# Initial semaphore credits for the recurrent loop, split between the GpSimd prologue and the Vector set-up

A Trainium2 kernel in raw Bass, reviewed for correctness before it was run.

## The reference

~~~python
import numpy as np
import jax
import jax.numpy as jnp
def _softmax(x, axis=-1):
    return jax.nn.softmax(x, axis=axis)
def _gelu(x):
    return jax.nn.gelu(x, approximate=True)
def _silu(x):
    return jax.nn.silu(x)
def _sigmoid(x):
    return jax.nn.sigmoid(x)
def _layernorm(x, axis=-1, eps=1e-05):
    m = jnp.mean(x, axis=axis, keepdims=True)
    v = jnp.var(x, axis=axis, keepdims=True)
    return (x - m) / jnp.sqrt(v + eps)
def _scatter_add(tgt, idx, src, axis=0):
    return tgt.at[idx].add(src)
def _segment_sum(src, seg, n):
    return jax.ops.segment_sum(src, seg, n)
kernel_name = 'mk_gnn_ffn_d1_gnn_r8_6375b1'
def setup_inputs(seed: int=0):
    np.random.seed(seed)
    _w = jnp.asarray
    def _rec_inputs():
        import jax
        import jax.numpy as jnp
        _gk = jax.random.key(seed)
        x = 7.22e-05 + 1 * jax.random.normal(jax.random.fold_in(_gk, 1), (1250, 512), jnp.float32)
        _s = jax.random.randint(jax.random.fold_in(_gk, 2), (10000,), 0, 1250, jnp.int32)
        _d = jax.random.randint(jax.random.fold_in(_gk, 3), (10000,), 0, 1250, jnp.int32)
        _loop = jnp.arange(1250, dtype=jnp.int32)
        src = jnp.concatenate([_s, _d, _loop])
        dst = jnp.concatenate([_d, _s, _loop])
        _o = jnp.argsort(dst, stable=True)
        src = src[_o]
        dst = dst[_o]
        edge_weight = jax.random.uniform(jax.random.fold_in(_gk, 12), (21250,), jnp.float32, 0.0, 0.999994)
        return (x, src, dst, edge_weight)
    x, src, dst, edge_weight = _rec_inputs()
    def _L0_gnn_setup():
        import jax, jax.numpy as jnp
        import numpy as np
        N = 2048
        D = 512
        NNZ = 20480
        NUM_ITERS = 10
        key = jax.random.key(seed)
        k1, k2, k3, k4 = jax.random.split(key, 4)
        x = jax.random.normal(k1, (N, D), dtype=jnp.float32)
        edge_val = jax.random.uniform(k2, (NNZ,), dtype=jnp.float32)
        edge_row = jnp.sort(jax.random.randint(k3, (NNZ,), 0, N, dtype=jnp.int32))
        edge_col = jax.random.randint(k4, (NNZ,), 0, N, dtype=jnp.int32)
        alpha = jnp.zeros((1,), dtype=jnp.float32)
        beta = jnp.zeros((1,), dtype=jnp.float32)
        sigma = jnp.ones((1,), dtype=jnp.float32)
        return {'x': x, 'alpha': alpha, 'beta': beta, 'sigma': sigma, 'edge_val': edge_val, 'edge_row': edge_row, 'edge_col': edge_col, 'num_iters': NUM_ITERS}
    _L0_gnn_all = _L0_gnn_setup()
    _L0_gnn_in = {k: v for k, v in _L0_gnn_all.items() if k in ('alpha', 'beta', 'sigma')}
    del _L0_gnn_all
    def _L0_ffn_setup():
        import jax, jax.numpy as jnp
        import numpy as np
        B, T, I, H, S = (64, 128, 512, 512, 4)
        def _lstm_activate(gates, c):
            i, f, g, o = jnp.split(gates, 4, axis=-1)
            c_new = jax.nn.sigmoid(f) * c + jax.nn.sigmoid(i) * jnp.tanh(g)
            h_new = jax.nn.sigmoid(o) * jnp.tanh(c_new)
            return (h_new, c_new)
        key = jax.random.key(seed)
        ks = jax.random.split(key, 7)
        sc_i = 1.0 / np.sqrt(I)
        sc_h = 1.0 / np.sqrt(H)
        x = jax.random.normal(ks[0], (B, T, I), jnp.float32)
        W_ih = jax.random.normal(ks[1], (S, 4 * H, I), jnp.float32) * sc_i
        W_hh = jax.random.normal(ks[2], (S, 4 * H, H), jnp.float32) * sc_h
        b_ih = jax.random.normal(ks[3], (S, 4 * H), jnp.float32) * sc_h
        b_hh = jax.random.normal(ks[4], (S, 4 * H), jnp.float32) * sc_h
        W_sel = jax.random.normal(ks[5], (S, 2 * H + I), jnp.float32) * sc_h
        b_sel = jax.random.normal(ks[6], (S,), jnp.float32) * sc_h
        return {'x': x, 'W_ih': W_ih, 'W_hh': W_hh, 'b_ih': b_ih, 'b_hh': b_hh, 'W_sel': W_sel, 'b_sel': b_sel}
    _L0_ffn_all = _L0_ffn_setup()
    _L0_ffn_in = {k: v for k, v in _L0_ffn_all.items() if k in ('W_ih', 'W_hh', 'b_ih', 'b_hh', 'W_sel', 'b_sel')}
    del _L0_ffn_all
    return {'x': x, 'src': src, 'dst': dst, 'edge_weight': edge_weight, 'L0_gnn_alpha': _L0_gnn_in['alpha'], 'L0_gnn_beta': _L0_gnn_in['beta'], 'L0_gnn_sigma': _L0_gnn_in['sigma'], 'L0_ffn_W_ih': _L0_ffn_in['W_ih'], 'L0_ffn_W_hh': _L0_ffn_in['W_hh'], 'L0_ffn_b_ih': _L0_ffn_in['b_ih'], 'L0_ffn_b_hh': _L0_ffn_in['b_hh'], 'L0_ffn_W_sel': _L0_ffn_in['W_sel'], 'L0_ffn_b_sel': _L0_ffn_in['b_sel']}
def reference(x, src, dst, edge_weight, L0_gnn_alpha, L0_gnn_beta, L0_gnn_sigma, L0_ffn_W_ih, L0_ffn_W_hh, L0_ffn_b_ih, L0_ffn_b_hh, L0_ffn_W_sel, L0_ffn_b_sel):
    import jax
    import jax.numpy as jnp
    def _L0_gnn_ref(x, alpha, beta, sigma, edge_val, edge_row, edge_col, num_iters):
        import jax, jax.numpy as jnp
        import numpy as np
        N = 2048
        D = 512
        NNZ = 20480
        NUM_ITERS = 10
        n = x.shape[0]
        xn = x * jax.lax.rsqrt(jnp.maximum(jnp.sum(x * x, axis=1, keepdims=True), 1e-12))
        sim_e = jnp.sum(xn[edge_row] * xn[edge_col], axis=-1)
        sim_e = jnp.where(edge_row == edge_col, 0.0, sim_e)
        s = jnp.exp(sigma[0])
        sigma_sq = 2.0 * s * s
        sim_e = jnp.exp(sim_e / (2.0 * sigma_sq))
        sup = edge_val * sim_e
        normalize = jax.ops.segment_sum(sup, edge_row, num_segments=n)
        a = jnp.exp(alpha[0])
        b = jnp.exp(beta[0])
        denom = b + normalize[:, None] * a + a
        def step(out, _):
            Ax = jax.ops.segment_sum(sup[:, None] * out[edge_col], edge_row, num_segments=n)
            out = (x * b + (Ax + out) * a) / denom
            return (out, None)
        out, _ = jax.lax.scan(step, x, None, length=num_iters)
        return out
    def _L0_ffn_ref(x, W_ih, W_hh, b_ih, b_hh, W_sel, b_sel):
        import jax, jax.numpy as jnp
        import numpy as np
        B, T, I, H, S = (64, 128, 512, 512, 4)
        def _lstm_activate(gates, c):
            i, f, g, o = jnp.split(gates, 4, axis=-1)
            c_new = jax.nn.sigmoid(f) * c + jax.nn.sigmoid(i) * jnp.tanh(g)
            h_new = jax.nn.sigmoid(o) * jnp.tanh(c_new)
            return (h_new, c_new)
        Bx, Tx, Ix = x.shape
        Sx, fourH, _ = W_ih.shape
        Hx = fourH // 4
        c0 = jnp.zeros((Bx, Hx), x.dtype)
        g0 = x[:, 0] @ W_ih[0].T + b_ih[0] + b_hh[0]
        h, c = _lstm_activate(g0, c0)
        def step(carry, x_t):
            h, c = carry
            sel_in = jnp.concatenate([h, c, x_t], axis=-1)
            logits = sel_in @ W_sel.T + b_sel
            onehot = jax.nn.one_hot(jnp.argmax(logits, axis=-1), Sx, dtype=x_t.dtype)
            g_all = jnp.einsum('bi,sgi->bsg', x_t, W_ih) + jnp.einsum('bh,sgh->bsg', h, W_hh) + b_ih + b_hh
            g = jnp.einsum('bsg,bs->bg', g_all, onehot)
            h2, c2 = _lstm_activate(g, c)
            return ((h2, c2), h2)
        xs = jnp.swapaxes(x[:, 1:], 0, 1)
        (_, _), hs = jax.lax.scan(step, (h, c), xs)
        outputs = jnp.concatenate([h[:, None], jnp.swapaxes(hs, 0, 1)], axis=1)
        return outputs
    x = x + _L0_gnn_ref(_layernorm(x, axis=-1), L0_gnn_alpha, L0_gnn_beta, L0_gnn_sigma, edge_weight, src, dst, 10)
    x = x + _L0_ffn_ref(_layernorm(x, axis=-1)[None], L0_ffn_W_ih, L0_ffn_W_hh, L0_ffn_b_ih, L0_ffn_b_hh, L0_ffn_W_sel, L0_ffn_b_sel)[0]
    return x
_drawn_inputs = setup_inputs
def setup_inputs(seed=0):
    import zlib
    import numpy as np
    out = dict(_drawn_inputs(seed))
    spreads = {}
    factors = {}
    for name, (base, spread) in spreads.items():
        noise = np.random.default_rng([zlib.crc32(name.encode()), seed]).standard_normal(out[name].shape)
        drawn = base * np.exp(spread * noise) if base else spread * noise
        out[name] = jnp.asarray(drawn.astype(out[name].dtype))
    for name, factor in factors.items():
        out[name] = (out[name] * factor).astype(out[name].dtype)
    return out
~~~

## The kernel before

This version passed the check below.

Parts that the change does not touch are left out, as marked.

~~~python
import concourse.bass as bass
from concourse import mybir
from contextlib import ExitStack
def gnn_then_selected_lstm(
    nc: bass.Bass,
    x: bass.AP,
    src_main: bass.AP,
    src_tail: bass.AP,
    dst_main: bass.AP,
    dst_tail: bass.AP,
    ew_main: bass.AP,
    ew_tail: bass.AP,
    scalars: bass.AP,
    w_ih: bass.AP,
    w_hh: bass.AP,
    b_ih: bass.AP,
    b_hh: bass.AP,
    w_sel_state: bass.AP,
    w_sel_x: bass.AP,
    out: bass.AP,
):
    f32, f16, i32, u32 = mybir.dt.float32, mybir.dt.float16, mybir.dt.int32, mybir.dt.uint32
    ALU, ACT, AX = mybir.AluOpType, mybir.ActivationFunctionType, mybir.AxisListType
    P = 128
    N, D = x.shape
    RT = -(-N // P)
    NP = RT * P
    LAST = N - (RT - 1) * P
    KC = D // P
    S = w_sel_x.shape[2]
    G = 4
    SUB = D // P
    EC = src_main.shape[1]
    ET = src_tail.shape[0]
    NQ = 4
    ECP = -(-(EC + 1) // NQ) * NQ
    NN = NP * NP
    CW = NN // P + 1
    ITERS = 10
    ZC = -(-CW // 4)
    ZEROS = [(z, min(ZC, CW - z)) for z in range(0, CW, ZC)]
    COLS = [(c, min(512, NP - c)) for c in range(0, NP, 512)]
    TB = 64
    BLOCKS = -(-N // TB)
    UNITS = S * 4 * 4
    SG = S * G
    AHEAD = (BLOCKS - 1) * TB
    EPS = 1e-5
    SET = 126
    A, B = 11, 13
    MS, OS = 15, 11
    GATE_SCALE = float(2 ** (A + B + 1))
    PIECES = ((0, 2 * P, 0), (2 * P, P, 3 * P), (3 * P, P, 2 * P))
    WB = 4
    WIT = S * KC * 2 // WB
    adj = [nc.dram_tensor(f"adjacency_{b}", (P * CW,), f32, kind="Internal").ap() for b in range(2)]
    pick_dram = nc.dram_tensor("guessed_sets", (NP,), i32, kind="Internal").ap()
    x1_dram = nc.dram_tensor("x1_rows", (NP, D), f32, kind="Internal").ap()
    ctx = ExitStack()
    with ctx:
        def sb(name, shape, dt, where=ctx):
            return where.enter_context(nc.sbuf_tensor(name, shape, dt))
        def sem(name):
            return ctx.enter_context(nc.semaphore(name))
# ... lines 65 to 86 left out
        with ExitStack() as graph:
            sim = sb("sim", [P, 2, NP], f32, graph)
            X = sb("X", [P, RT, D], f32, graph)
# ... lines 90 to 118 left out
        XB = adj_words[:, 0:RT * D].rearrange("p (t d) -> p t d", t=RT)
        T = adj_words[:, RT * D:2 * RT * D].rearrange("p (t d) -> p t d", t=RT)
        inv_b = sim[:, 0, :]
        adiag = [one[:, q, :] for one, part in ((kdiag, range(NQ)), (same, range(NQ)), (junk, range(2, NQ))) for q in part]
        wring = sb("wring", [P, SUB, KC, P], f32)
        WH = sb("WH", [P, S * KC, 2, 4, D], f16)
# ... lines 125 to 151 left out
        ps = ctx.enter_context(nc.psum_tensor("ps", [P, 8, 512], f32))
# ... lines 153 to 219 left out
        unit_mm = sem("unit_mm")
        unit_out = sem("unit_out")
        rows_in = sem("rows_in")
        hist_free = sem("hist_free")
        h_ready = sem("h_ready")
        owsel_ready = sem("owsel_ready")
        lx_set = sem("lx_set")
        logits_mm = sem("logits_mm")
# ... lines 228 to 232 left out
        pick_seen = sem("pick_seen")
        guess_mm = sem("guess_mm")
        settled = sem("settled")
        ogate_mm = sem("ogate_mm")
        oturned = sem("oturned")
        osum_ready = sem("osum_ready")
        otan_ready = sem("otan_ready")
        turned = sem("turned")
        gx_set = sem("gx_set")
        gates_ready = sem("gates_ready")
        acts_ready = sem("acts_ready")
        cprod_ready = sem("cprod_ready")
        osig_ready = sem("osig_ready")
        c_ready = sem("c_ready")
        tanc_ready = sem("tanc_ready")
        h_full = sem("h_full")
        h_high = sem("h_high")
        x1_back = [sem(f"x1_back{b}") for b in range(2)]
        out_mm = sem("out_mm")
        out_sum = sem("out_sum")
        out_done = [sem(f"out_done{b}") for b in range(2)]
        EIT = ECP // NQ
        NCH = len(COLS)
        TQ = [(q, min(4, RT - q)) for q in range(0, RT, 4)]
        NTQ = KC * len(TQ)
        EARLY = 8
        block = ctx.enter_context(nc.Block())
        @block.sync
        def _(sp):
            sp.wait_ge(zero_set, 1)
            sp.dma_start(X[:, 0:RT - 1, :], x[0:(RT - 1) * P, :].rearrange("(t p) d -> p t d", p=P)).then_inc(x_in, 16)
            sp.dma_start(X[0:LAST, RT - 1, :], x[(RT - 1) * P:N, :]).then_inc(x_in, 16)
            sp.wait_ge(zero_set, 2)
            for b in range(2):
                for z0, zn in ZEROS:
                    sp.dma_start(adj[b].rearrange("(p n) -> p n", p=P)[:, z0:z0 + zn], Adj1[:, 0:zn]).then_inc(adj_zeroed, 16)
            for b in range(2):
                sp.wait_ge(scattered[b], 16 * EIT * (NQ // 2))
            rows = [one[0:NN].rearrange("(t p n) -> p t n", p=P, n=NP) for one in adj]
            for r in range(RT):
                sp.dma_start(Adj1[:, r * NP:(r + 1) * NP], rows[0][:, r, :]).then_inc(adj_in[r], 16)
                if r >= 2:
                    sp.wait_ge(adj_sum, r - 1)
                sp.dma_start(sim[:, r % 2, :], rows[1][:, r, :]).then_inc(adj_in[r], 16)
            w_units = w_ih.rearrange("p s g (k u n) -> p s g k u n", k=KC, u=SUB)
            order = [0, 1, 3, 2]
            def load_unit(q, g, u):
                sp.dma_start(wring[:, u, :, :], w_units[:, bass.ds(q % S, 1), order[g], :, u, :].rearrange("p a k n -> p (a k) n")
                             ).then_inc(wring_in[u], 16)
            def load_slice(q, g, k):
                sp.dma_start(wring[:, k, :, :].rearrange("p u n -> p (u n)"),
                             w_ih[:, bass.ds(q, 1), order[g], k * D:(k + 1) * D].rearrange("p a n -> p (a n)")
                             ).then_inc(wring_in[k], 16)
            sp.wait_ge(m_ready, RT)
            for k in range(KC):
                load_slice(sp.snap(0), 0, k)
            sp.wait_ge(x1_ready, 1)
            sp.dma_start(x1_dram.rearrange("(t p) d -> p t d", p=P), X[:, :, :]).then_inc(x1_out, 16)
            for g in range(1, G):
                for k in range(KC):
                    if k < KC - 1:
                        sp.wait_ge(wring_free, g * (KC - 1) + k + 1)
                    else:
                        sp.wait_ge(proj_mm, g * SUB + SUB)
                    load_slice(sp.snap(0), g, k)
            sp.wait_ge(lx_ready, 1)
            sp.dma_start(pick_dram.rearrange("(t p) -> p t", p=P), pick_t[:, :], allow_slow_non_contiguous=True).then_inc(lx_out, 16)
            with sp.Fori(1, S) as q:
                for g in range(G):
                    for k in range(KC):
                        if k < KC - 1:
                            sp.wait_ge(wring_free, sp.snap(q * (G * (KC - 1)) + (g * (KC - 1) + k + 1)))
                        else:
                            sp.wait_ge(proj_mm, sp.snap(q * (G * SUB) + (g * SUB + SUB)))
                        load_slice(q, g, k)
            sp.wait_ge(lx_out, 16)
            sp.dma_start(pick_row[0:1, :], pick_dram.rearrange("(a t) -> a t", a=1)).then_inc(rows_in, 16)
            sp.wait_ge(proj_mm, UNITS + SUB)
            for g in range(G):
                for u in range(SUB):
                    if g > 0:
                        sp.wait_ge(wcur_set, (g - 1) * SUB + u + 1)
                    load_unit(sp.snap(0), g, u)
            with sp.Fori(1, (BLOCKS - 1) * S) as q:
                for g in range(G):
                    for u in range(SUB):
                        sp.wait_ge(wcur_set, sp.snap(q * (G * SUB) + ((g - 1) * SUB + u + 1)))
                        load_unit(q, g, u)
            sp.wait_ge(wcur_set, AHEAD)
            for u in range(SUB):
                sp.wait_ge(wring_in[u], 16 * BLOCKS * SG)
            for t in range(RT):
                b = t % 2
                if t >= 2:
                    sp.wait_ge(out_sum, SUB * (t - 1))
                sp.dma_start(x1_t[:, b, :], x1_dram[t * P:(t + 1) * P, :]).then_inc(x1_back[b], 16)
            for b in range(2):
                sp.wait_ge(out_done[b], 16 * (RT // 2))
        @block.gpsimd
        def _(pool):
            pool.wait_ge(consts, 1)
            pool.affine_select(out=below[:, :], in_=ones[:, :], compare_op=ALU.is_gt, fill=0.0, base=0,
                               pattern=[[-1, P]], channel_multiplier=1).then_inc(masks, 1)
            pool.affine_select(out=not_ident[:, :], in_=ones[:, :], compare_op=ALU.not_equal, fill=0.0, base=0,
                               pattern=[[-1, P]], channel_multiplier=1).then_inc(masks, 1)
            pool.wait_ge(consts, 2)
            pool.affine_select(out=ident[:, :], in_=ident[:, :], compare_op=ALU.not_equal, fill=1.0, base=0,
                               pattern=[[-1, P]], channel_multiplier=1).then_inc(masks, 1)
            pool.iota(dump_i[:, :], pattern=[[0, 1]], base=NN, channel_multiplier=1).then_inc(masks, 1)
            for one in (guess_mm, settled, ogate_mm, gx_set, acts_ready, turned, oturned, cprod_ready, otan_ready, osig_ready):
                pool.sem_inc(one, 1)
            last_word = pool.alloc_register("last_word")
            pool.reg_mov(last_word, P * CW - 1)
            pool.wait_ge(adj_zeroed, 16 * 2 * len(ZEROS))
            for q in range(NQ):
                pool.sem_inc(places_free[q], 1)
            def scatter(q, n):
                pool.wait_ge(places_ready[q], n)
                pool.wait_ge(edge_out[q], n)
                pool.sem_inc(scatter_seen, 1)
                pool.indirect_dma_start(
                    out=adj[q % 2].rearrange("(n a) -> n a", a=1),
                    out_offset=bass.IndirectOffsetOnAxis(ap=where_[:, q, :], axis=0),
                    in_=total[:, q, :], in_offset=None, compute_op=ALU.add,
                    bounds_check=last_word, oob_is_err=True).then_inc(scattered[q % 2], 16)
            def landed(q, n16):
                pool.wait_ge(scattered[q % 2], n16)
                pool.sem_inc(places_free[q], 1)
            scatter(0, 1)
            scatter(1, 1)
            landed(0, 16)
            scatter(2, 1)
            landed(1, 16)
            scatter(3, 1)
            landed(2, 32)
            with pool.Fori(1, EIT) as i:
                n = pool.snap(i + 1)
                before = pool.snap(i * 32)
                first = pool.snap(i * 32 + 16)
                second = pool.snap(i * 32 + 32)
                scatter(0, n)
                landed(3, before)
                scatter(1, n)
                landed(0, first)
                scatter(2, n)
                landed(1, first)
                scatter(3, n)
                landed(2, second)
            landed(3, 32 * EIT)
            def low_part(new, r, n):
                pool.wait_ge(t_high, n)
                pool.tensor_tensor(new[:, 1, r, :], T[:, r, :], new[:, 0, r, :], ALU.subtract).then_inc(t_low, 1)
            for r in range(RT):
                low_part(O_parts[1], r, r + 1)
            with pool.Fori(0, ITERS // 2 - 1) as i:
                for half in range(2):
                    for r in range(RT):
                        low_part(O_parts[half], r, pool.snap(i * (2 * RT) + (RT + half * RT + r + 1)))
            for r in range(RT):
                low_part(O_parts[0], r, (ITERS - 1) * RT + r + 1)
            for b in range(WB):
                pool.sem_inc(whh_low[b], 1)
            with pool.Fori(0, WIT) as i:
                n = pool.snap(i + 1)
                for b in range(WB):
                    j = 2 * (b % 2)
                    chunk = bass.ds(i * (WB // 2) + b // 2, 1)
                    pool.wait_ge(whh_high[b], n)
                    for first, size, to in PIECES:
                        part = pool.tensor_tensor(WH[:, chunk, 1, j:j + 2, to:to + size].rearrange("p a j n -> p (a j) n"),
                                                  wst[:, b, :, first:first + size],
                                                  WH[:, chunk, 0, j:j + 2, to:to + size].rearrange("p a j n -> p (a j) n"),
                                                  ALU.subtract)
                    part.then_inc(whh_low[b], 1)
            pool.wait_ge(rows_in, 16)
            pool.wait_ge(lx_ready, 2)
            def logits_of(t):
                pool.tensor_tensor(lx_now[:, :], lx_t[:, bass.ds(t // P, 1), :].rearrange("p t s -> p (t s)"),
                                   ident[:, bass.ds(t % P, 1)].broadcast_to([P, S]), ALU.mult).then_inc(lx_set, 1)
            logits_of(pool.snap(0))
            def keep_state(t, n):
                pool.wait_ge(h_full, n)
                pool.tensor_copy(hist[:, :, bass.ds(t, 1)].rearrange("p s t -> p (s t)"), hfull[:, :]).then_inc(hist_free, 1)
            def next_logits(t, n):
                pool.wait_ge(logits_mm, n)
                logits_of(pool.snap(t + 1))
            with pool.Fori(0, BLOCKS - 1) as b:
                pool.wait_ge(unit_out, pool.snap(b * TB + 1))
                pool.tensor_copy(xcur[:, :, :], xT[:, :, bass.ds(b * TB + TB, TB)])
                with pool.Fori(0, TB // SUB) as i:
                    for u in range(SUB):
                        t = pool.snap(b * TB + i * SUB + u)
                        n = pool.snap(t + 1)
                        pool.wait_ge(wring_in[u], pool.snap(b * (16 * SG) + i * 16 + (16 * SG + 16)))
                        pool.wait_ge(unit_out, n)
                        pool.sem_inc(pieces_seen, 1)
                        pool.tensor_copy(wcur[:, :, :], wring[:, u, :, :]).then_inc(wcur_set, 1)
                        next_logits(t, n)
                        keep_state(t, n)
            with pool.Fori(AHEAD, N) as t:
                n = pool.snap(t + 1)
                next_logits(t, n)
                keep_state(t, n)
        @block.scalar
        def _(act):
            chain = [0]
            def link(ins):
                chain[0] += 1
                ins.then_inc(a, 1)
                act.wait_ge(a, chain[0])
# ... lines 443 to 519 left out
            def gates_of(t):
# ... lines 521 to 526 left out
                act.activation(gx_now[:, :], gxb[:, bass.ds(t % (2 * TB), 1), bass.ds(r * (G * SUB) - (SET + 1) * (G * SUB), G * SUB)].rearrange("p t c -> p (t c)"),
                               ACT.Copy).then_inc(gx_set, 1)
                act.wait_ge(gates_ready, n)
                act.activation(acts[:, 0:3 * SUB], gates[:, :], ACT.Tanh, scale=1.0 / GATE_SCALE).then_inc(acts_ready, 1)
                act.wait_ge(osum_ready, n)
                act.activation(otan[:, :], osum[:, 1, :], ACT.Tanh, scale=1.0 / GATE_SCALE).then_inc(otan_ready, 1)
                act.wait_ge(c_ready, act.snap(n + 1))
                act.activation(tanc[:, :], acts[:, 3 * SUB:4 * SUB], ACT.Tanh, scale=0.5).then_inc(tanc_ready, 1)
                return n
            with act.Fori(0, BLOCKS - 1) as b:
                with act.Fori(0, TB) as i:
                    n = gates_of(act.snap(b * TB + i))
                    act.wait_ge(unit_mm, n)
                    act.activation(gxb[:, bass.ds(((b + 1) % 2) * TB, TB), bass.ds(i, 1)].rearrange("p t c -> p (t c)"), unit_ps, ACT.Identity,
                                   scale=gscale[:, bass.ds(i, 1)], bias=ubias[:, bass.ds(i, 1)]).then_inc(unit_out, 1)
                act.wait_ge(unit_out, act.snap(b * TB + (TB + 1)))
                act.sem_inc(block_seen, 1)
            with act.Fori(AHEAD, N) as t:
# ... lines 545 to 551 left out
        def _(dve):
# ... lines 553 to 571 left out
            def inverse_root(to, first=0, end=RT):
                to_c, root_c, newton_c, square_c = (one[:, first:end] for one in (to, root, newton, square))
                roots[0] += 1
                dve.sem_inc(square_ready, 1)
# ... lines 576 to 656 left out
            link(dve.tensor_scalar(den[:, :], den[:, :], ab[:, 0:1], ab[:, 1:2], ALU.mult, ALU.add))
            link(dve.tensor_scalar(den[:, :], den[:, :], ab[:, 0:1], None, ALU.add))
            link(dve.reciprocal(den[:, :], den[:, :]))
            link(dve.tensor_scalar(adn[:, :], den[:, :], ab[:, 0:1], float(2 ** MS), ALU.mult, ALU.mult))
            for r in range(RT):
                dve.tensor_scalar(adiag[r], ident[:, :], adn[:, r:r + 1], None, ALU.mult).then_inc(adiag_set, 1)
            link(dve.tensor_scalar(bdn[:, :], den[:, :], ab[:, 1:2], float(2 ** OS), ALU.mult, ALU.mult))
            dve.wait_ge(arow_mm, RT)
            for c, (c0, m) in enumerate(COLS):
                link(dve.tensor_copy(inv_b[:, c0:c0 + m], ps[:, 4 + c, 0:m]))
            def low_of_m(r):
                dve.wait_ge(m_high, r + 1)
                dve.tensor_tensor(M_parts[:, 1, r, :], Adj[:, r, :], M_parts[:, 0, r, :], ALU.subtract).then_inc(m_low, 1)
            for r in range(RT):
                link(dve.tensor_tensor(Adj[:, r, :], Adj[:, r, :], inv_b, ALU.mult))
                blk = Adj[:, r, r * P:(r + 1) * P]
                dve.scalar_tensor_tensor(out=blk, in0=ident[:, :], scalar=adn[:, r:r + 1], in1=blk,
                                         op0=ALU.mult, op1=ALU.add).then_inc(m_ready, 1)
                if r > 0:
                    low_of_m(r - 1)
            low_of_m(RT - 1)
            dve.wait_ge(m_low, RT)
            for r in range(RT):
                dve.tensor_scalar(T[:, r, :], O0[:, r, :], float(2 ** OS), None, ALU.mult).then_inc(t_ready, 1)
            for r in range(RT):
                link(dve.tensor_scalar(XB[:, r, :], O0[:, r, :], bdn[:, r:r + 1], None, ALU.mult))
            dve.sem_inc(prop_ready, 1)
            def next_rows(r, n):
                dve.wait_ge(prop_mm, n)
                dve.scalar_tensor_tensor(out=T[:, r, :], in0=ps[:, r % 8, :], scalar=float(2.0 ** -MS), in1=XB[:, r, :],
                                         op0=ALU.mult, op1=ALU.add).then_inc(t_ready, 1)
            def finished_rows(r):
                dve.wait_ge(t_ready, ITERS * RT + r + 1)
                link(dve.scalar_tensor_tensor(out=X[:, r, :], in0=T[:, r, :], scalar=float(2.0 ** -OS), in1=X[:, r, :],
                                              op0=ALU.mult, op1=ALU.add))
                link(dve.bn_stats(stats[:, r, :], X[:, r, :]))
            def normalised_rows(first, end):
                layernorm_scale(first, end)
                for r in range(first, end):
                    dve.tensor_scalar(O1[:, r, :], X[:, r, :], mv[:, r, 0:1], rstd[:, r:r + 1], ALU.subtract, ALU.mult).then_inc(y_ready, 1)
            with dve.Fori(0, ITERS - 1) as i:
                for r in range(RT):
                    next_rows(r, dve.snap(i * RT + (r + 1)))
            dve.wait_ge(t_low, ITERS * RT)
            for r in range(RT):
                next_rows(r, (ITERS - 1) * RT + r + 1)
                finished_rows(r)
                if r == EARLY - 1:
                    normalised_rows(0, EARLY)
            dve.sem_inc(x1_ready, 1)
            normalised_rows(EARLY, RT)
            dve.wait_ge(small_in, 16 * 5)
            link(dve.tensor_tensor(biases[:, :], biases[:, :], bias2[:, :], ALU.add))
            bv = biases[:, :].rearrange("p (s g c) -> p s g c", s=S, g=G)
            link(dve.tensor_scalar(bv[:, :, 0:3, :], bv[:, :, 0:3, :], GATE_SCALE / 2, None, ALU.mult))
            link(dve.tensor_scalar(bv[:, :, 3:4, :], bv[:, :, 3:4, :], GATE_SCALE, None, ALU.mult))
            link(dve.tensor_scalar(wsel[:, :, 0:SUB], wsel[:, :, 0:SUB], 0.5, None, ALU.mult))
            link(dve.tensor_scalar(wsel[:, :, SUB:2 * SUB], wsel[:, :, SUB:2 * SUB], 0.5, None, ALU.mult))
            gv = gscale[:, :].rearrange("p (s g c) -> p s g c", s=S, g=G)
            link(dve.memset(gv[:, :, :, :], GATE_SCALE / 2))
            link(dve.memset(gv[:, :, 2:3, :], GATE_SCALE))
            dve.wait_ge(graph_free, 1)
            dve.wait_ge(x1_out, 16)
            uv = ubias[:, :].rearrange("p (s g c) -> p s g c", s=S, g=G)
            link(dve.tensor_copy(uv[:, :, 0:2, :], bv[:, :, 0:2, :]))
            link(dve.tensor_copy(uv[:, :, 2:3, :], bv[:, :, 3:4, :]))
            link(dve.tensor_copy(uv[:, :, 3:4, :], bv[:, :, 2:3, :]))
            dve.wait_ge(lx_mm, 1)
            bsel = scal_b[:, 3:3 + S].rearrange("p (a s) -> p a s", a=1).broadcast_to([P, RT, S])
            link(dve.tensor_tensor(lx_t[:, :, :], ps[:, 0, 0:RT * S].rearrange("p (t s) -> p t s", s=S), bsel, ALU.add))
            link(dve.memset(lx_t[0:1, 0, :], 0.0))
            link(dve.memset(lx_t[0:1, 0, 0:1], 1.0))
            link(dve.tensor_reduce(lx_m[:, :], lx_t[:, :, :], AX.X, ALU.max))
            link(dve.tensor_tensor(lx_w[:, :, :], lx_t[:, :, :], lx_m[:, :].rearrange("p (t a) -> p t a", a=1).broadcast_to([P, RT, S]), ALU.is_ge))
            link(dve.tensor_tensor(lx_w[:, :, :], lx_w[:, :, :], ramp[:, :].rearrange("p (a s) -> p a s", a=1).broadcast_to([P, RT, S]), ALU.mult))
            dve.tensor_reduce(pick_t[:, :], lx_w[:, :, :], AX.X, ALU.max).then_inc(lx_ready, 1)
            dve.sem_inc(proj_out, SUB)
            dve.sem_inc(wring_free, KC - 1)
            dve.sem_inc(proj_mm, SUB)
            with dve.Fori(0, SG) as q:
                for u in range(SUB):
                    unit = dve.snap(q * SUB + u)
                    dve.wait_ge(proj_mm, dve.snap(q * SUB + (SUB + u + 1)))
                    dve.tensor_scalar(gxb[:, 0:TB, bass.ds(unit, 1)].rearrange("p t c -> p (t c)"), ps[:, 4 + u, 0:TB],
                                      gscale[:, bass.ds(unit, 1)], ubias[:, bass.ds(unit, 1)], ALU.mult, ALU.add).then_inc(proj_out, 1)
            for b in range(WB):
                dve.wait_ge(whh_low[b], WIT + 1)
            dve.wait_ge(proj_mm, UNITS + SUB)
            dve.wait_ge(proj_out, UNITS + SUB)
            link(dve.memset(gate_ps, 0.0))
            link(dve.memset(ogate_ps, 0.0))
            link(dve.memset(acts[:, 3 * SUB:4 * SUB], 0.0))
            link(dve.memset(lx_now[:, :], 0.0))
            for s in range(S):
                link(dve.memset(marks[:, s:s + 1], float(2 ** (S - 1 - s))))
            dve.sem_inc(lx_ready, 1)
            link(dve.memset(tanc[:, :], 0.0))
            link(dve.memset(owsel[:, :, :], 0.0))
            link(dve.tensor_copy(wselT[:, :, :], wsel[:, :, :].rearrange("p s c -> p c s")))
            dve.memset(hparts[:, :, :], 0.0).then_inc(h_ready, 1)
            for one in (tanc_ready, h_high, owsel_ready, c_ready, unit_out):
                dve.sem_inc(one, 1)
            dve.sem_inc(hist_free, 2)
            def choose(n):
                dve.wait_ge(logits_mm, n)
                dve.tensor_reduce(lmax[:, :], logit_ps, AX.X, ALU.max).then_inc(lmax_ready, 1)
                dve.wait_ge(lmax_ready, n)
                dve.scalar_tensor_tensor(out=lmark[:, :], in0=logit_ps, scalar=lmax[:, 0:1], in1=marks[:, :],
                                         op0=ALU.is_ge, op1=ALU.mult, accum_out=pick[:, :]).then_inc(pick_ready, 1)
            def cell(m):
                dve.wait_ge(guess_mm, m)
                dve.wait_ge(settled, m)
                dve.tensor_reduce(hsum[:, :], gate_ps.rearrange("p (c q) -> p c q", q=32), AX.X, ALU.add,
                                  apply_transpose=True).then_inc(turned, 1)
                dve.wait_ge(turned, m)
                dve.wait_ge(gx_set, m)
                dve.tensor_tensor(gates[:, :], hsum[:, :], gx_now[:, 0:3 * SUB], ALU.add).then_inc(gates_ready, 1)
                dve.wait_ge(ogate_mm, m)
                dve.tensor_reduce(osum[:, 0, :], ogate_ps.rearrange("p (c q) -> p c q", q=32), AX.X, ALU.add,
                                  apply_transpose=True).then_inc(oturned, 1)
                dve.wait_ge(oturned, m)
                dve.tensor_tensor(osum[:, 1, :], osum[:, 0, :], gx_now[:, 3 * SUB:4 * SUB], ALU.add).then_inc(osum_ready, 1)
                dve.wait_ge(acts_ready, m)
                dve.scalar_tensor_tensor(out=cprod[:, :], in0=acts[:, 0:2 * SUB], scalar=1.0, in1=acts[:, 2 * SUB:4 * SUB],
                                         op0=ALU.add, op1=ALU.mult).then_inc(cprod_ready, 1)
                dve.wait_ge(cprod_ready, m)
                dve.scalar_tensor_tensor(out=acts[:, 3 * SUB:4 * SUB], in0=cprod[:, SUB:2 * SUB], scalar=0.5, in1=cprod[:, 0:SUB],
                                         op0=ALU.mult, op1=ALU.add).then_inc(c_ready, 1)
                dve.wait_ge(otan_ready, m)
                dve.tensor_scalar(osig[:, :], otan[:, :], 1.0, float(2 ** B), ALU.add, ALU.mult).then_inc(osig_ready, 1)
                dve.wait_ge(hist_free, m)
                dve.scalar_tensor_tensor(out=owsel[:, :, :], in0=otan[:, :].rearrange("p (c a) -> p c a", a=1).broadcast_to([P, SUB, S]),
                                         scalar=1.0, in1=wselT[:, SUB:2 * SUB, :], op0=ALU.add, op1=ALU.mult).then_inc(owsel_ready, 1)
                dve.wait_ge(tanc_ready, m)
                dve.wait_ge(osig_ready, m)
                dve.tensor_tensor(hfull[:, :], osig[:, :], tanc[:, :], ALU.mult).then_inc(h_full, 1)
                dve.tensor_tensor(hparts[:, :, 0], osig[:, :], tanc[:, :], ALU.mult).then_inc(h_high, 1)
                dve.wait_ge(h_high, m)
                dve.tensor_tensor(hparts[:, :, 1], hfull[:, :], hparts[:, :, 0], ALU.subtract).then_inc(h_ready, 1)
            choose(1)
            def step(t):
                m = dve.snap(t + 2)
                cell(m)
                choose(m)
            with dve.Fori(0, N - 1) as t:
                step(t)
            cell(N + 1)
            for t in range(RT):
                b = t % 2
                rows = P if t < RT - 1 else LAST
                if t >= 2:
                    dve.wait_ge(out_done[b], 16 * (t // 2))
                dve.wait_ge(x1_back[b], 16 * (t // 2 + 1))
                dve.wait_ge(out_mm, t + 1)
                x1_v = x1_t[0:rows, b, :].rearrange("p (j s q) -> p s j q", j=4, s=SUB)
                out_v = out_t[0:rows, b, :].rearrange("p (j s q) -> p s j q", j=4, s=SUB)
                for s in range(SUB):
                    dve.scalar_tensor_tensor(out=out_v[:, s, :, :],
                                             in0=ps[0:rows, 2 + b, s * P:(s + 1) * P].rearrange("p (j q) -> p j q", j=4),
                                             scalar=float(2.0 ** -(B + 1)), in1=x1_v[:, s, :, :],
                                             op0=ALU.mult, op1=ALU.add).then_inc(out_sum, 1)
        @block.tensor
        def _(pe):
            pe.wait_ge(consts, 1)
            pe.wait_ge(small_in, 16 * 5)
            nc.tensor.matmul(ps[:, 7, 0:3 + S], ones[0:1, :], scal[0:1, :], start=True, stop=True).then_inc(scal_mm, 1)
            pe.wait_ge(masks, 4)
            pe.wait_ge(scal_mm, 2)
            def transposes(src, first, ready, banks_free):
                for q, (r0, m) in enumerate(TQ):
                    if q == 1:
                        banks_free()
                    for k in range(KC):
                        i = first + q * KC + k
                        if i >= 8:
                            pe.wait_ge(trans_out, i - 7)
                        for r in range(r0, r0 + m):
                            if k == 0:
                                pe.wait_ge(ready, r + 1)
                            last = nc.tensor.transpose(ps[:, i % 8, (r - r0) * P:(r - r0 + 1) * P],
                                                       src[:, r, k * P:(k + 1) * P], ident[:, :])
                        last.then_inc(trans_mm, 1)
            transposes(O1, 0, xn_ready, lambda: None)
            pe.wait_ge(trans_out, NTQ)
            def similarity(r, c):
                c0, m = COLS[c]
                if r >= 1:
                    pe.wait_ge(sim_exp, NCH * (r - 1) + c + 1)
                for k in range(KC):
                    last = nc.tensor.matmul(ps[:, 5 + c, 0:m], xT[:, k, r * P:(r + 1) * P],
                                            xT[:, k, c0:c0 + m], start=(k == 0), stop=(k == KC - 1))
                last.then_inc(sim_mm, 1)
            for i in range(EIT):
                for b in range(NQ):
                    pe.wait_ge(kd_ready[b], i + 1)
                    nc.tensor.matmul(key_ps[b], ones[:, :], kdiag[:, b, :], start=True, stop=True).then_inc(kr_ready[b], 1)
                for b in range(NQ):
                    pe.wait_ge(same_ready[b], i + 1)
                    nc.tensor.matmul(total_ps[b], same[:, b, :], ew[:, i * NQ + b:i * NQ + b + 1],
                                     start=True, stop=True).then_inc(total_mm[b], 1)
                if i < RT * NCH:
# ... lines 858 to 904 left out
            def logits(n):
                pe.wait_ge(lx_set, n)
                nc.tensor.matmul(logit_ps, ones[:, 0:1], lx_now[:, :], start=True, stop=False)
                pe.wait_ge(c_ready, n)
                for k in range(SUB):
                    nc.tensor.matmul(logit_ps, acts[:, 3 * SUB + k:3 * SUB + k + 1], wselT[:, k, :], start=False, stop=False)
                pe.wait_ge(tanc_ready, n)
                pe.wait_ge(owsel_ready, n)
                for k in range(SUB):
                    last = nc.tensor.matmul(logit_ps, tanc[:, k:k + 1], owsel[:, k, :], start=False, stop=(k == SUB - 1))
# ... lines 915 to 923 left out
            def output_products(s):
                for k in range(KC):
                    for part in range(2):
                        for j in range(4):
                            last = nc.tensor.matmul(ogate_ps[32 * j:32 * j + 2, :], hparts[:, k, :], WH[:, s * KC + k, part, j, 3 * P:4 * P],
                                                    start=(k == 0 and part == 0), stop=(k == KC - 1 and part == 1),
                                                    tile_position=(0, 32 * j))
                last.then_inc(ogate_mm, 1)
            def of_set(value, work):
                with pe.If_lt(value, SET + 3):
# ... lines 934 to 948 left out
            def step(t, n):
                pe.reg_mov(guess, guess_next)
                def guessed(s):
                    logits(n)
                    pe.wait_ge(h_ready, n)
                    cell_products(s, guess_mm)
                    pe.reg_load(guess_next, pick_row[0:1, bass.ds(t + 1, 1)])
                    pe.wait_ge(pick_ready, n)
# ... lines 957 to 959 left out
                    with pe.If_eq(chosen, SET + S - s):
                        pe.sem_inc(settled, 1)
                        output_products(s)
                def repeated(s):
                    cell_products(s, settled)
                    output_products(s)
                of_set(guess, guessed)
# ... lines 967 to 985 left out
def kernel(**inputs):
# ... lines 987 to 991 left out
    P, D, S = 128, get["x"].shape[1], get["L0_ffn_W_ih"].shape[0]
# ... lines 993 to 1023 left out
    for name, a in arrays.items():
        a = np.ascontiguousarray(a)
        given[f"in_{name}"] = a
        args.append(nc.dram_tensor(f"in_{name}", a.shape, mb.dt.from_np(a.dtype), kind="ExternalInput").ap())
    out = nc.dram_tensor("out_rows", get["x"].shape, mb.dt.from_np(get["x"].dtype), kind="ExternalOutput").ap()
# ... lines 1029 to 1032 left out
~~~

## The change

The recurrent phase starts its handshake semaphores one count ahead, so that trip t can wait on t+1 or t+2 without a special first step. This version gives the opening counts of `tanc_ready`, `h_high` and `unit_out` in the GpSimd prologue, next to the ten counts already given there. The Vector engine then issues three fewer semaphore instructions between its last memset and the first step. `owsel_ready` and `c_ready` stay on the Vector engine, where they publish the initial state.

~~~diff
--- before.py
+++ after.py
@@ -338,9 +338,10 @@
             pool.wait_ge(consts, 2)
             pool.affine_select(out=ident[:, :], in_=ident[:, :], compare_op=ALU.not_equal, fill=1.0, base=0,
                                pattern=[[-1, P]], channel_multiplier=1).then_inc(masks, 1)
             pool.iota(dump_i[:, :], pattern=[[0, 1]], base=NN, channel_multiplier=1).then_inc(masks, 1)
-            for one in (guess_mm, settled, ogate_mm, gx_set, acts_ready, turned, oturned, cprod_ready, otan_ready, osig_ready):
+            for one in (guess_mm, settled, ogate_mm, gx_set, acts_ready, turned, oturned, cprod_ready, otan_ready, osig_ready,
+                        tanc_ready, h_high, unit_out):
                 pool.sem_inc(one, 1)
             last_word = pool.alloc_register("last_word")
             pool.reg_mov(last_word, P * CW - 1)
             pool.wait_ge(adj_zeroed, 16 * 2 * len(ZEROS))
@@ -753,9 +754,9 @@
             link(dve.memset(tanc[:, :], 0.0))
             link(dve.memset(owsel[:, :, :], 0.0))
             link(dve.tensor_copy(wselT[:, :, :], wsel[:, :, :].rearrange("p s c -> p c s")))
             dve.memset(hparts[:, :, :], 0.0).then_inc(h_ready, 1)
-            for one in (tanc_ready, h_high, owsel_ready, c_ready, unit_out):
+            for one in (owsel_ready, c_ready):
                 dve.sem_inc(one, 1)
             dve.sem_inc(hist_free, 2)
             def choose(n):
                 dve.wait_ge(logits_mm, n)
~~~

## The check

The check is the build for the chip, then a run in the instruction-level simulator with its race detector on. The run must end, and the outputs must be finite and agree with the reference within bounds. The ways it can end:

A. it passes
B. a data race: two accesses to the same memory (SBUF, PSUM or DRAM) that nothing orders, a PSUM bank conflict among them
C. a semaphore race: a wait that different increments can meet, or an increment or clear that is not ordered with a wait and can change what the wait sees
D. deadlock or hang: instructions wait on each other for ever, whether the build finds the cycle, the simulator stops, or the run times out
E. NaN or inf turns up in an output or on the way
F. wrong values: finite, but they differ from the reference by more than the check allows
G. a read of memory that was never written or still holds another tile's data, or an access out of bounds
H. the build refuses the kernel: no space, an operand or instruction that the hardware rules do not allow, or a check of the builder such as low-precision accumulation
I. the chip stops the program with an error

## The review, before the run

Only the engine and the time of three +1 increments change. Totals stay the same, so the question is what each old increment published besides its count.

**`tanc_ready`.** Tensor waits on it in `logits(1)`, then multiplies `tanc[:, k:k + 1]`. The count no longer follows `link(dve.memset(tanc[:, :], 0.0))`, so it alone would allow an uninitialised or racing read. Before it, however, Tensor executes `pe.wait_ge(c_ready, n)` with n=1. That count still comes from the Vector engine after the linked memsets of `tanc` and `owsel` and the linked `wselT` copy. `owsel_ready` is also waited on before the `tanc` matmuls. The initial read is ordered.

Scalar's first real increment follows `c_ready >= 2`. That needs `cell(2)`, which needs `guess_mm >= 2`, which Tensor raises after `logits(1)`. No Scalar increment can therefore satisfy Tensor's wait for 1. The Vector wait for m=2 needs the credit plus Scalar's first increment, as before.

**`h_high`.** The visible wait is Vector's own `dve.wait_ge(h_high, m)`, with m starting at 2. One credit plus the `hparts[:, :, 0]` write makes 2. Tensor's first read of `hparts` comes after `pe.wait_ge(h_ready, n)`, and `h_ready` is still attached to the `hparts` memset. `cprod_ready` already has this shape: GpSimd credit, Vector increment, Vector wait. GpSimd's credit precedes Vector's increment through `dve.wait_ge(whh_low[b], WIT + 1)`, since GpSimd raises `whh_low` later in its program.

**`unit_out`.** GpSimd's first wait, `b * TB + 1` = 1, is now met by its own earlier increment and no longer holds it behind Vector's set-up. It then writes `xcur` and, after `wring_in[u]`, `wcur`. Both may lie in space used earlier by the graph phase, so this needs another ordering.

That ordering is `pool.wait_ge(lx_ready, 2)`, ahead of `logits_of(pool.snap(0))`. Vector raises the second `lx_ready` after waiting for `graph_free`, `x1_out`, `proj_mm` at `UNITS + SUB` and `proj_out` at `UNITS + SUB`. The linked memsets of `gate_ps`, `ogate_ps`, `acts` and `lx_now` also precede it.

Between that point and the old credit, Vector only writes `tanc`, `owsel`, `wselT` and `hparts`. Vector waits on no other engine in that stretch. GpSimd may now overlap these four writes, but it touches none of those tensors.

Later counts: the wait for t+1 means the credit plus t Scalar evacuations, so `wcur` is reused only after unit t-1 is consumed. At b=1 the wait is 65, the credit plus 64 units, before `xcur` is overwritten. Scalar's `b * TB + (TB + 1)` wait agrees. Scalar's first increment follows `unit_mm`, which depends on the `wcur` copy made after GpSimd's wait, so it cannot meet that wait in the credit's place.

**Deadlock.** The credits sit before GpSimd's first long wait and need only `consts`. No wait becomes harder to satisfy.

**PSUM.** The first unit products need `wcur_set`, and `logits(1)` needs `lx_set`. Both follow `lx_ready >= 2`, so the projection reads of banks 4 to 7 and the PSUM memsets are complete.

**Everything else.** Shapes, dtypes, arithmetic and DMA are untouched. Vector's `hist_free` credit of 2 stays in place. The new credits need no data, capacity or extra semaphore.

Least trust goes to the omitted Tensor lines around `cell_products` and the main loop. A wait there on `h_high` or `unit_out` at 1, used as the only guard for initial data, would now be empty. The visible `h_ready` wait and the data dependence on `wcur_set` make that unlikely.

Chances: A 87%, B 4%, C 5%, D 1%, E 0.5%, F 1%, G 1%, H 0.3%, I 0.2%.

Forecast: A.

## The result

The version passed the check.

## An earlier try

An earlier version of this change failed with a data race:

~~~text
RaceCondition: Single-core race (core 0)
WRITE(wselT) without proper synchronization with prior op READ(wselT) which is PE instruction #3875, but this WRITE is only synchronized with PE instructions through #3873.
Prior Instruction I-4616 :  PE Matmult wait:S[c_ready]>=R[PE_tmp_4611] out=[dt.float32@ps_set+512:[[4096, 1], [1, 4]]] in=[dt.float32@wselT_set:[[32, 128], [1, 4]], dt.float32@acts_set+12:[[16, 128], [1, 1]]] start_tensor_calc=False stop_tensor_calc=False tile_size=(128, 32) tile_position=(0, 0) 
Current Instruction I-2375 : DVE TensorCopy wait:S[v]>=170 out=[dt.float32@wselT_set:[[32, 128], [1, 32]]] in=[dt.float32@wsel_set:[[32, 128], [1, 8], [8, 4]]]  update:S[v]++1
~~~

From that version to this one:

~~~diff
--- before.py
+++ after.py
@@ -334,19 +334,19 @@
             pool.affine_select(out=below[:, :], in_=ones[:, :], compare_op=ALU.is_gt, fill=0.0, base=0,
                                pattern=[[-1, P]], channel_multiplier=1).then_inc(masks, 1)
             pool.affine_select(out=not_ident[:, :], in_=ones[:, :], compare_op=ALU.not_equal, fill=0.0, base=0,
                                pattern=[[-1, P]], channel_multiplier=1).then_inc(masks, 1)
             pool.wait_ge(consts, 2)
             pool.affine_select(out=ident[:, :], in_=ident[:, :], compare_op=ALU.not_equal, fill=1.0, base=0,
                                pattern=[[-1, P]], channel_multiplier=1).then_inc(masks, 1)
             pool.iota(dump_i[:, :], pattern=[[0, 1]], base=NN, channel_multiplier=1).then_inc(masks, 1)
             for one in (guess_mm, settled, ogate_mm, gx_set, acts_ready, turned, oturned, cprod_ready, otan_ready, osig_ready,
-                        h_high, owsel_ready, c_ready, unit_out):
+                        tanc_ready, h_high, unit_out):
                 pool.sem_inc(one, 1)
             last_word = pool.alloc_register("last_word")
             pool.reg_mov(last_word, P * CW - 1)
             pool.wait_ge(adj_zeroed, 16 * 2 * len(ZEROS))
             for q in range(NQ):
                 pool.sem_inc(places_free[q], 1)
             def scatter(q, n):
                 pool.wait_ge(places_ready[q], n)
                 pool.wait_ge(edge_out[q], n)
@@ -749,19 +749,20 @@
             link(dve.memset(acts[:, 3 * SUB:4 * SUB], 0.0))
             link(dve.memset(lx_now[:, :], 0.0))
             for s in range(S):
                 link(dve.memset(marks[:, s:s + 1], float(2 ** (S - 1 - s))))
             dve.sem_inc(lx_ready, 1)
             link(dve.memset(tanc[:, :], 0.0))
             link(dve.memset(owsel[:, :, :], 0.0))
             link(dve.tensor_copy(wselT[:, :, :], wsel[:, :, :].rearrange("p s c -> p c s")))
             dve.memset(hparts[:, :, :], 0.0).then_inc(h_ready, 1)
-            dve.sem_inc(tanc_ready, 1)
+            for one in (owsel_ready, c_ready):
+                dve.sem_inc(one, 1)
             dve.sem_inc(hist_free, 2)
             def choose(n):
                 dve.wait_ge(logits_mm, n)
                 dve.tensor_reduce(lmax[:, :], logit_ps, AX.X, ALU.max).then_inc(lmax_ready, 1)
                 dve.wait_ge(lmax_ready, n)
                 dve.scalar_tensor_tensor(out=lmark[:, :], in0=logit_ps, scalar=lmax[:, 0:1], in1=marks[:, :],
                                          op0=ALU.is_ge, op1=ALU.mult, accum_out=pick[:, :]).then_inc(pick_ready, 1)
             def cell(m):
                 dve.wait_ge(guess_mm, m)
~~~

## Which parts matter

Each of these was run through the same check:

- the change without its part at lines 342 to 342 (from `for one in (guess_mm, settled, ogate_mm, gx_set, acts_ready, turned, o`) of the kernel before: deadlocked ("DeadlockException: Deadlock detected! / simulate(): machine quiescent with 7 timeline(s) still parked — deadlock: /   core 0 I-1516: parked on SemWait { wait: SyncWait { sync_type: semaphore, id: 222, ant_name: Some("pick_ready"), wait_mode: sem_ge_reg, wait_value: None, wait_reg: Some("Activation_tmp_1513") }, receive_overhead_ns: 4 }")
- the change without its part at lines 757 to 757 (from `for one in (tanc_ready, h_high, owsel_ready, c_ready, unit_out):`) of the kernel before: failed with a data race ("RaceCondition: Single-core race (core 0) / READ(tanc) without proper synchronization with prior op WRITE(tanc) which is Activation instruction #378, but this READ is only synchronized with Activation instructions through #377. / Prior Instruction I-1546 : ACT Activation wait:S[c_ready]>=R[Activation_tmp_1543] out=[dt.float32@tanc_set:[[4, 128], [1, 4]]] in=[dt.float32@acts_set+12:[[16, 128], [1, 4]], 0, 0.5, 0] func=ActivationFunctionType.Tanh  update:S[tanc_ready]++1")

## Why

The change moves three opening counts and leaves their totals alone. It holds because whatever a reader needs of the data that an old count used to publish is still published by another wait, earlier in the reader's own order.

**`tanc_ready`.** Tensor runs the waits of `logits(1)` in a fixed order: `pe.wait_ge(lx_set, n)`, then `pe.wait_ge(c_ready, n)`, then `pe.wait_ge(tanc_ready, n)` and `pe.wait_ge(owsel_ready, n)`. The first `c_ready` count still comes from Vector, in `for one in (owsel_ready, c_ready):`. That stands after the linked memsets of `tanc` and `owsel` and the linked copy into `wselT`. Once Tensor passes `c_ready >= 1`, the initial `tanc` is therefore in place, and the early `tanc_ready` count only has to be a number.

**The near miss.** The earlier try made the opposite choice: it gave `c_ready` and `owsel_ready` from GpSimd and kept `tanc_ready` on Vector.

- `c_ready >= 1` was then true long before the recurrent phase.
- `lx_set` did not help. It follows `pool.wait_ge(lx_ready, 2)`, and Vector raises that count before it copies `wselT`.
- The matmuls right after the `c_ready` wait read `wselT` before Tensor reaches `tanc_ready`.
- The tool reported that pair: a Matmult waiting on `c_ready` and reading `wselT`, and the DVE TensorCopy writing it.
- `acts`, the other operand of that Matmult, is not the one the race names. Its memset precedes the second `lx_ready` count.

**Exactly one count each.** With both the old and the new lists in place, each of the three semaphores starts at 2. `dve.wait_ge(tanc_ready, m)` with m = 2 could then pass before Scalar's first write of `tanc`, and so could Tensor's wait at n = 2. The run failed with READ(tanc) ordered through Activation #377 where #378 was needed. The printed text does not name the reading engine.

With neither list, the run deadlocked, and the printed park is Scalar's on `pick_ready`. The code gives a cycle:

- Tensor in `logits(1)` waits for `tanc_ready >= 1` before its last matmuls.
- Vector in `choose(1)` waits for `logits_mm` before it raises `pick_ready`.
- Scalar is parked on `pick_ready`. By instruction number, I-1516 stands before I-1546, the tanh that raises `tanc_ready`, though the two ids come from two builds with different credit lists.

Only one of the seven parked timelines is printed, so the rest of the cycle is counted from code.

**`unit_out`.** GpSimd's first wait is `b * TB + 1` = 1 at b = 0, and its own count now meets it. The copies into `xcur` and `wcur` are still held by `pool.wait_ge(lx_ready, 2)`. Vector gives that second count after `graph_free`, `x1_out`, the last `proj_mm` and the last `proj_out`. After it, up to where the old `unit_out` count stood, Vector writes only `tanc`, `owsel`, `wselT` and `hparts`, and GpSimd's copies touch none of them. Later waits count as before: 65 at b = 1 is one credit plus 64 evacuations.

**`h_high`.** The visible wait is Vector's own, `dve.wait_ge(h_high, m)` at m = 2: one credit plus the write of `hparts[:, :, 0]`. The initial `hparts` reaches Tensor through `h_ready`, which is attached to the memset itself.

**Not settled.** No run moves one of the three counts alone, so each one's separate part is read from code. `c_ready` kept on Vector with `owsel_ready` moved is not run. Several Tensor and Scalar lines are left out; the pass covers them, but the argument does not. No timing is shown, so any gain is unknown.

## On a chip

The pass leaves open whether Vector's `dve.sem_inc` of `c_ready` still comes after the linked writes on silicon. The Trainium skill's "PSUM — Partial Sum Buffer" page says an increment run on the sequencer follows the dispatch of earlier instructions, not their completion, so the waits made by `link`, whose Vector definition is among the lines left out, must hold it back; how `sem_inc` is carried out is not shown, and no chip run is shown.

## The review in hindsight

The forecast was right. The deciding step was to ask what each old count published besides its number, and to find for `tanc` that "Tensor executes `pe.wait_ge(c_ready, n)` with n=1" first, with that count still on Vector after the linked memsets and the `wselT` copy. The earlier try confirms it: with `c_ready` given early, the `wselT` read raced.

The review also found the substitute for `unit_out` in `pool.wait_ge(lx_ready, 2)` and listed the four Vector writes that now may overlap GpSimd. That closed the place in the printed code where an engine is really released earlier.

Its totals argument matches the two runs with a part left out: no credit deadlocks, and a doubled credit races on `tanc`. No real flaw stands out. Its step from `unit_mm` to the `wcur` copy rests on Tensor lines that are left out, and it named those lines as the least trusted place.

## What to carry to other kernels

When an opening semaphore count moves to an earlier point or another engine, list the data the old count published and find the wait that still covers it. In an in-order reader some wait that stands before each read must carry that data; another wait before the same first read may then be a bare count, as `tanc_ready` is here behind `c_ready`. Check that each moved count is given exactly once: here none deadlocked, and two ended in a race on a read of `tanc`. When an engine's own early count frees its first wait, look for an earlier wait in that engine's program that still holds back its first writes.
